# A change to a kernel

A Trainium2 kernel in raw Bass. Each change is traced through the code before it is run; then its result is given, and at the end why.

## The inputs

From the reference program:

~~~python
kernel_name = 'mk_hybrid_d1_jaxref_r8_a42d21'
~~~

The reference program's inputs, by name, type and shape:

~~~text
L0_attn_a_u: float32 [16, 256, 128]
L0_attn_a_W_in: float32 [548, 128]
L0_attn_a_conv_w: float32 [288, 1, 4]
L0_attn_a_conv_b: float32 [288]
L0_attn_a_dt_bias: float32 [4]
L0_attn_a_A_log: float32 [4]
L0_attn_a_D: float32 [4]
L0_attn_a_norm_w: float32 [256]
L0_attn_a_W_out: float32 [128, 256]
L0_attn_b_Win: float32 [512, 128]
L0_attn_b_A_log: float32 [256, 16]
L0_attn_b_WB: float32 [16, 128]
L0_attn_b_WC: float32 [16, 128]
L0_attn_b_Wdt: float32 [256, 128]
L0_attn_b_bdt: float32 [256]
L0_attn_b_dt_bias: float32 [256]
L0_attn_b_gamma: float32 [256]
L0_attn_b_beta: float32 [256]
L0_attn_b_Wout: float32 [128, 256]
L0_ffn_wqkv: float32 [2, 128, 1536]
L0_ffn_q_scale: float32 [2, 64]
L0_ffn_k_scale: float32 [2, 64]
L0_ffn_wo: float32 [2, 512, 128]
L0_ffn_ln_g: float32 [2, 128]
L0_ffn_ln_b: float32 [2, 128]
L0_ffn_w1: float32 [2, 128, 682]
L0_ffn_b1: float32 [2, 682]
L0_ffn_w2: float32 [2, 341, 128]
L0_ffn_b2: float32 [2, 128]
~~~

## The kernel

This version passes the check below. Parts that the changes do not touch are left out, as marked.

~~~python
import numpy as np
import concourse.bass as bass
from concourse import mybir
from contextlib import ExitStack
D, SEQ, BATCH = 128, 256, 16
NT = 2 * SEQ
PAIRS = BATCH // 2
NTOK = BATCH * SEQ
HEADS, DH, WINDOW, DEPTH = 8, 64, 64, 2
INNER = HEADS * DH
HID = 341
HID_TILES = [(0, 128), (128, 128), (256, HID - 256)]
DI = 256
NS = 16
# ... lines 15 to 29 left out
FIRST, N_FIRST = layout([
    ("ident", 128), ("mean128", 128), ("mean256", 128), ("ones", 128), ("le", 128), ("strict", 256),
# ... lines 32 to 35 left out
REST, N_REST = layout(
    [("rotary", 2 * 4 * DH)]
    + [(f"{name}{l}", n) for l in range(DEPTH) for name, n in LAYER]
    + [("b_win", 4 * 128), ("b_wbc", 32), ("b_wdt", 2 * 128), ("b_alog", 2 * NS), ("b_bdt", 2), ("b_dtb", 2),
       ("b_gamma", 2), ("b_beta", 2), ("b_wout", 2 * 128)])
BF, N_BF = layout([("ident16", 128), ("band", 384), ("causal", 384), ("sel", 32 * 128)])
def program(nc, x_in, first_in, rest_in, bf_in, out):
# ... lines 43 to 45 left out
    with ctx:
# ... lines 47 to 54 left out
        def F(name, a=0, b=None, p=128):
            at, n = FIRST[name]
            return first[0:p, at + a:at + (n if b is None else b)]
        def W(name, a=0, b=None, p0=0, p=128):
            at, n = REST[name]
            return rest[p0:p, at + a:at + (n if b is None else b)]
# ... lines 61 to 66 left out
        def shared(phase, shape):
            at = used.get(phase, 0)
            n = int(np.prod(shape[1:]))
            used[phase] = at + n
            assert used[phase] <= ARENA
            a = arena[0:shape[0], at:at + n]
            if len(shape) == 3:
                a = a.rearrange("p (a b) -> p a b", a=shape[1])
            if len(shape) == 4:
                a = a.rearrange("p (a b c) -> p a b c", a=shape[1], b=shape[2])
            return a
        psum = ctx.enter_context(nc.psum_tensor("psum", [128, 8, 512], f32))
        bank = [psum[:, k, :] for k in range(8)]
        STAT = bank[7]
        XC = sb("XC", [128, NT])
        CEN = sb("CEN", [128, NT])
        LSQ = sb("LSQ", [128, NT])
        LLOG = LRS = LSQ
        LRS2 = sb("LRS2", [128, NT])
        CEN2 = sb("CEN2", [128, NT])
        LSQ2 = sb("LSQ2", [128, NT])
# ... lines 88 to 95 left out
        def ln_pe(pe, n, src):
            pe.wait_ge(ln_in, n + 1)
            nc.tensor.matmul(STAT, F("mean128"), src, start=True, stop=True).then_inc(ln_mean, 1)
            pe.wait_ge(ln_sq, n + 1)
            nc.tensor.matmul(STAT, F("mean128"), LSQ[:, :], start=True, stop=True).then_inc(ln_var, 1)
        def ln_act(act, n):
# ... lines 102 to 104 left out
            nc.scalar.activation(LLOG[:, :], STAT, ACT.Ln, bias=eps_col[:, :]).then_inc(ln_log, 1)
            act.wait_ge(ln_log, n + 1)
            nc.scalar.activation(LRS[:, :], LLOG[:, :], ACT.Exp, scale=-0.5).then_inc(ln_rs, 1)
        def ln_dve(dve, n, src, dst):
            dve.wait_ge(ln_mean, n + 1)
            nc.vector.tensor_tensor(CEN[:, :], src, STAT, ALU.subtract).then_inc(ln_cen, 1)
            dve.wait_ge(ln_rs, n + 1)
            dve.wait_ge(ln_cen, n + 1)
            nc.vector.tensor_tensor(dst, pair(CEN), pair(LRS), ALU.mult).then_inc(ln_out, 1)
# ... lines 114 to 120 left out
        sg_bias = sb("sg_bias", [128, 2 * NS])
        th_bias = sb("th_bias", [128, 2 * NS])
# ... lines 123 to 134 left out
        XN = sb("XN", [128, 2, SEQ + CONV - 1])
        ZS = shared("ssd", [128, 2, NT])
        Y = shared("ssd", [128, 2, NT])
        YS = shared("ssd", [128, 2, NT])
        used["mamba"] = used["ssd"]
        XA = shared("ssd", [128, 2, NT])
        BA = shared("ssd", [NS, NT])
        CA = shared("ssd", [NS, NT])
# ... lines 143 to 145 left out
        LM = shared("ssd", [128, 2, 384])
        MM = shared("ssd", [128, 2, 384])
        XT = shared("ssd", [128, 4, DI])
# ... lines 149 to 173 left out
        R = shared("layers", [128, NTOK])
        QKT = [shared("layers", [128, 8, NT]) for _ in range(2)]
        VT = [shared("layers", [128, 4, INNER]) for _ in range(2)]
        OT = shared("layers", [128, 4, NT])
        HA = sb("HA", [128, NT])
        HF = sb("HF", [128, NT])
        HN = sb("HN", [128, NT])
        SQN = shared("layers", [128, 2, INNER])
        CQ = shared("layers", [128, 2, INNER])
# ... lines 183 to 190 left out
        PT = shared("layers", [128, 2, 384])
        GE = shared("layers", [128, 3, NT])
        S_BANK, P_BANK, O_BANK = (0, 1), 2, 4
        QK_BANK = (5, 6)
        V_BANK = bank[3]
        HID_BANK = ((V_BANK, STAT, V_BANK), (STAT, V_BANK, STAT))
# ... lines 197 to 201 left out
        f_ptp = sem("f_ptp")
        f_pta = sem("f_pta")
        f_ptd = sem("f_ptd")
        f_pv = sem("f_pv")
        f_oe = sem("f_oe")
        f_at = sem("f_at")
        f_r1 = sem("f_r1")
        f_g = sem("f_g")
        f_ge = sem("f_ge")
        f_a = sem("f_a")
        f_ga = sem("f_ga")
        f_ff = sem("f_ff")
        f_r2 = sem("f_r2")
        f_x = sem("f_x")
        f_h = sem("f_h")
        f_pj = sem("f_pj")
        f_sq = sem("f_sq")
        f_ss = sem("f_ss")
        f_sl = sem("f_sl")
        f_sr = sem("f_sr")
        f_sc = sem("f_sc")
        f_prod = sem("f_prod")
        f_rope = sem("f_rope")
        f_qk = sem("f_qk")
        f_xp = sem("f_xp")
        f_qkt = sem("f_qkt")
        f_vp = sem("f_vp")
        f_v = sem("f_v")
        class Norm:
            def __init__(self, tag):
                (self.ready, self.mean, self.cen, self.sq, self.var, self.log, self.rs, self.out) = (
                    sem(f"{tag}_{x}") for x in ("ready", "mean", "cen", "sq", "var", "log", "rs", "out"))
        inner, outer = Norm("fi"), Norm("fo")
        DEEP = 4
        XI = shared("mamba", [128, 2, NT])
        AV = shared("mamba", [128, 2, NT])
        WV = shared("mamba", [128, 2, NT])
        LV = shared("mamba", [128, 2, NT])
        PV = shared("mamba", [128, 2, NT])
        U = [shared("mamba", [128, 2, NT]) for _ in range(2)]
        LD = [shared("mamba", [128, 2, NT]) for _ in range(2)]
        BR = shared("mamba", [96, NT])
# ... lines 244 to 253 stand in the diff
        m_bb = sem("m_bb")
        m_bc = sem("m_bc")
        m_rg = sem("m_rg")
        m_ab = sem("m_ab")
        m_wu = sem("m_wu")
        m_vb = sem("m_vb")
        m_hs = sem("m_hs")
        m_pc = sem("m_pc")
        m_acc = sem("m_acc")
        m_in = sem("m_in")
        m_zp = sem("m_zp")
        m_zg = sem("m_zg")
        m_zs = sem("m_zs")
        m_vp = sem("m_vp")
        m_abs = sem("m_abs")
        m_exp = sem("m_exp")
        m_w = sem("m_w")
        m_lost = sem("m_lost")
        m_ln = sem("m_ln")
        m_max = sem("m_max")
        m_l1p = sem("m_l1p")
        m_dt = sem("m_dt")
        m_dc = sem("m_dc")
        m_ld = sem("m_ld")
        m_xp = sem("m_xp")
        m_xi = sem("m_xi")
        m_u = sem("m_u")
        m_bp = sem("m_bp")
        m_bs = sem("m_bs")
        m_bd = sem("m_bd")
        m_g = sem("m_g")
        m_mean = sem("m_mean")
        m_cen = sem("m_cen")
        m_sq = sem("m_sq")
        m_var = sem("m_var")
        m_log = sem("m_log")
        m_rs = sem("m_rs")
        m_n = sem("m_n")
        m_out = sem("m_out")
        m_x = sem("m_x")
        out_done = sem("out_done")
        block = ctx.enter_context(nc.Block())
        LN_A, LN_M = 0, PAIRS
        class Slot:
            def __init__(self, eng, ph, i, j, last=None):
                self.eng, self.ph, self.i, self.j = eng, ph, i, j
                last = j if last is None else last
                self.looped = not isinstance(i, int)
                self.post = 1 <= j and last <= SLOTS
                self.pre = -1 <= j and last <= SLOTS - 2
                self.outer = last + 2 < PAIRS
                self.last = last
            def has(self, m):
                return 0 <= self.j + m and self.last + m < SLOTS
            def side(self, m=0):
                return (self.j + m) % 2
            def layer(self, m):
                assert (self.j + m) // PAIRS == (self.last + m) // PAIRS
                return (self.j + m) // PAIRS
            def tokens(self, m):
                at = (self.j + m) % PAIRS * NT
                return bass.ds(self.i * (2 * NT) + at, NT) if self.looped else slice(at, at + NT)
            def wait(self, semaphore, per, n, slot=0):
                self.count(semaphore, 2 * per, per * (SLOTS * self.ph + self.j + slot) + n)
# ... lines 318 to 342 left out
        class Turn:
            def __init__(self, eng, i, j):
                self.eng, self.i, self.j = eng, i, j
                self.looped = not isinstance(i, int)
                self.states = 0 <= j < PAIRS
                self.before = 1 <= j
                self.after = j < PAIRS - 1
            def wait(self, semaphore, per, n, pair=0):
                const = per * (self.j + pair) + n
                if self.looped:
                    assert const > 0
                    self.eng.wait_ge(semaphore, self.i * (2 * per) + const)
                elif const > 0:
                    self.eng.wait_ge(semaphore, const)
            def tokens(self, m):
                at = (self.j + m) * NT
                return bass.ds(self.i * (2 * NT) + at, NT) if self.looped else slice(at, at + NT)
# ... lines 360 to 371 left out
        def _(sp_):
            sp_.dma_start(first[:, :], first_in).then_inc(in_first, 16)
            sp_.dma_start(X[:, :], x_in).then_inc(in_x, 16)
            sp_.dma_start(tabs16[:, :], bf_in).then_inc(in_first, 16)
            sp_.dma_start(rest[:, :], rest_in).then_inc(in_rest, 16)
            with sp_.Fori(0, PAIRS) as i:
                sp_.wait_ge(f_x, i + (PAIRS + 1))
                sp_.dma_start(out[:, bass.ds(i * NT, NT)], X[:, bass.ds(i * NT, NT)]).then_inc(out_done, 16)
            sp_.wait_ge(out_done, 16 * PAIRS)
        @block.gpsimd
        def _(pool):
            pool.wait_ge(in_first, 32)
            with pool.Fori(0, PAIRS) as i:
                pool.wait_ge(a_adt, i + 1)
                for q in range(8):
                    b, h = divmod(q, SSD_HEADS)
                    if q >= 2:
                        pool.wait_ge(a_seg, i * 8 + (q - 1))
                    a = adt[:, :].rearrange("p (b t h) -> p b t h", b=2, t=2)[:, b, :, h:h + 1]
                    nc.gpsimd.tensor_tensor(AM[:, q % 2, 0:2, :], F("strict").rearrange("p (t s) -> p t s", t=2),
                                            a.to_broadcast([128, 2, 128]), ALU.mult)
                    nc.gpsimd.tensor_tensor(AM[:, q % 2, 2, :], F("ones"), a[:, 1, :].to_broadcast([128, 128]),
                                            ALU.mult).then_inc(a_am, 1)
            def pool_slot(k):
                if k.outer:
                    if k.j > -2:
                        k.wait_pair(outer.cen, 1)
                    nc.gpsimd.tensor_copy(XC[:, :], X[:, k.tokens(2)]).then_inc(outer.ready, 1)
                if not k.pre:
                    return
                for n in range(8):
                    part = n % 2
                    k.wait(f_prod, 8, n + 1, slot=1)
                    nc.gpsimd.tensor_tensor(CQ[:, part, :], CQ[:, part, :], SQN[:, part, :], ALU.add).then_inc(f_rope, 1)
                    k.wait(f_rope, 8, n + 1, slot=1)
                    k.wait(f_sc, 8, n + 1, slot=1)
                    heads = CQ[:, part, :].rearrange("p (h d) -> p h d", d=DH)
                    nc.gpsimd.tensor_tensor(heads, heads, SC[:, part, :].unsqueeze(2).to_broadcast([128, HEADS, DH]),
                                            ALU.mult).then_inc(f_qk, 1)
            def layers_pool(ph):
                passes(pool, ph, pool_slot)
            pool.wait_ge(a_x, PAIRS)
            layers_pool(0)
            def pool_turn(t):
# ... lines 416 to 425 stand in the diff
                    if k == 23:
                        t.wait(m_ln, 1, 1, pair=1)
                        t.wait(m_lost, 1, 1, pair=1)
                        nc.gpsimd.tensor_tensor(LV[:, :, :], LV[:, :, :], AV[:, :, :], ALU.subtract).then_inc(m_l1p, 1)
                    if k == 25:
                        t.wait(m_l1p, 1, 1, pair=1)
                        t.wait(m_max, 2, 2, pair=1)
                        nc.gpsimd.tensor_tensor(LV[:, :, :], LV[:, :, :], PV[:, :, :], ALU.add).then_inc(m_dt, 1)
                    if k == 28:
                        t.wait(m_dt, 1, 1, pair=1)
                        t.wait(m_xi, 2, 2, pair=1)
                        t.wait(m_wu, STEPS, STEPS, pair=-1)
                        nc.gpsimd.tensor_tensor(U[(t.j + 1) % 2][:, :, :], LV[:, :, :], XI[:, :, :], ALU.mult).then_inc(m_u, 1)
            pairs(pool, pool_turn)
            pool.wait_ge(m_x, PAIRS)
            layers_pool(1)
        @block.tensor
        def _(pe):
            mm = nc.tensor.matmul
            pe.wait_ge(in_first, 32)
            pe.wait_ge(pre_a, 1)
            with pe.Fori(0, PAIRS) as i:
                ln_pe(pe, i + LN_A, XC[:, :])
                pe.wait_ge(ln_out, i + (LN_A + 1))
                for tt in range(4):
                    b, t = divmod(tt, 2)
                    last = mm(bank[5][:, 4 * tt:4 * tt + 4], XN[:, b, 3 + 128 * t:131 + 128 * t],
                              F("a_win", 544, 548), start=True, stop=True)
                last.then_inc(a_dt, 1)
                for k in range(2):
                    for c in range(CONV):
                        last = mm(bank[2 + k][:, :], convW[:, c, 128 * k:128 * k + 128], XN[:, :, c:c + SEQ],
                                  start=c == 0, stop=c == CONV - 1)
                    last.then_inc(a_z, 1)
                for k, dst in ((0, bank[4]), (1, bank[6])):
                    for c in range(CONV):
                        last = mm(dst[0:NS, :], convW[:, c, 256 + NS * k:256 + NS * (k + 1)], XN[:, :, c:c + SEQ],
                                  start=c == 0, stop=c == CONV - 1)
                    last.then_inc(a_z, 1)
                for k in range(2):
                    mm(bank[k][:, :], F("a_win", 128 * k, 128 * k + 128), XN[:, :, 3:3 + SEQ],
                       start=True, stop=True).then_inc(a_z, 1)
                pe.wait_ge(a_act, i * 6 + 4)
                for tt in range(4):
                    for k in range(2):
                        last = nc.tensor.transpose(bank[2 + tt // 2][:, 256 * (tt % 2) + 128 * k:256 * (tt % 2) + 128 * k + 128],
                                                   XA[:, k, 128 * tt:128 * tt + 128], F("ident"))
                    last.then_inc(a_xtp, 1)
                pe.wait_ge(a_act, i * 6 + 6)
                pe.wait_ge(a_xt, i * 4 + 4)
                def segsum(q):
# ... lines 477 to 481 left out
                    mm(seg[:, 0:128], AM[:, q % 2, 0, :], F("le"), start=False, stop=False)
                    mm(seg[:, 128:256], AM[:, q % 2, 0, :], F("ones"), start=False, stop=False)
                    mm(seg[:, 128:256], AM[:, q % 2, 2, :], F("le"), start=False, stop=False)
                    mm(seg[:, 256:384], AM[:, q % 2, 1, :], F("le"), start=False, stop=True).then_inc(a_seg, 1)
# ... lines 486 to 503 left out
                for k in range(2):
                    last = mm(STAT, F("mean256"), YS[:, k, :], start=k == 0, stop=k == 1)
                last.then_inc(a_ms, 1)
                pe.wait_ge(a_yn, i * 2 + 2)
                for k in range(2):
                    last = mm(STAT, F("a_wout", 128 * k, 128 * k + 128), Y[:, k, :], start=k == 0, stop=k == 1)
                last.then_inc(a_out, 1)
            pe.wait_ge(in_rest, 16)
            pe.wait_ge(a_x, PAIRS)
            for l in range(DEPTH):
                for g in range(2):
                    for m, (at, size) in enumerate(HID_TILES):
                        mm(bank[0][0:size, 8 * l + 3 * g + m:8 * l + 3 * g + m + 1],
                           W(f"w1{l}", HID * g + at, HID * g + at + size), W(f"lb{l}"), start=True, stop=True)
            for k in range(2):
                last = mm(bank[0][:, 16:17], W("b_wout", 128 * k, 128 * k + 128), W("b_beta", k, k + 1),
                          start=k == 0, stop=k == 1)
            last.then_inc(pre_ps, 1)
# ... lines 522 to 533 left out
            def flip(k, m, u):
                k.wait(f_p, 16, u + 1, slot=m)
                k.wait(f_pta if u % 2 else f_ptd, 8, (u + 1) // 2, slot=m)
                for c in range(3):
                    last = nc.tensor.transpose(bank[P_BANK][:, 128 * c:128 * c + 128],
                                               P[:, u % 2, 128 * c:128 * c + 128], F("ident"))
                last.then_inc(f_ptp, 1)
# ... lines 541 to 552 left out
            def out_projection(k, half):
# ... lines 554 to 558 left out
                for j in (2 * half, 2 * half + 1):
                    last = mm(STAT, W(f"wo{l}", 128 * j, 128 * j + 128), OT[:, j, :], start=j == 0, stop=j == 3)
                if half:
                    last.then_inc(f_at, 1)
            def inner_mean(k):
                k.wait(inner.ready, 1, 1, slot=-1)
                mm(STAT, F("mean128"), HF[:, :], start=True, stop=True).then_inc(inner.mean, 1)
            def inner_var(k):
                k.wait(inner.sq, 1, 1, slot=-1)
                mm(STAT, F("mean128"), LSQ[:, :], start=True, stop=True).then_inc(inner.var, 1)
            def hidden(k, half, m, done):
                at, size = HID_TILES[m]
                mm(HID_BANK[half][m][0:size, :], W(f"w1{k.layer(-1)}", half * HID + at, half * HID + at + size), HN[:, :],
                   start=True, stop=True).then_inc(done, 1)
            def gate_half(k, m):
                if m == 0:
                    k.wait(inner.out, 1, 1, slot=-1)
                elif m == 1:
# ... lines 577 to 589 left out
            def down_projection(k, m):
                size = HID_TILES[m][1]
                k.wait(f_ga, 3, max(m, 1) + 1, slot=-1)
                last = mm(STAT, W(f"w2{k.layer(-1)}", 128 * m, 128 * m + 128, p=size), GE[0:size, m, :],
                          start=m == 0, stop=m == 2)
                if m == 2:
                    last.then_inc(f_ff, 1)
            def outer_mean(k):
# ... lines 598 to 601 left out
                mm(STAT, F("mean128"), XC[:, :], start=True, stop=True).then_inc(outer.mean, 1)
            def outer_var(k):
                k.wait_pair(outer.sq, 2)
                mm(STAT, F("mean128"), LSQ2[:, :], start=True, stop=True).then_inc(outer.var, 1)
            def project(k, n):
# ... lines 607 to 610 left out
                mm(bank[QK_BANK[part]], HA[:, 128 * tt:128 * tt + 128],
                   W(f"wqkv{k.layer(1)}", INNER * part, INNER * part + INNER), start=True, stop=True).then_inc(f_pj, 1)
            def project_v(k, tt):
# ... lines 614 to 617 left out
                mm(V_BANK, HA[:, 128 * tt:128 * tt + 128], W(f"wqkv{k.layer(1)}", 2 * INNER, 3 * INNER),
                   start=True, stop=True).then_inc(f_vp, 1)
            def to_features(k, n):
                part = n % 2
                k.wait(f_qk, 8, n + 1, slot=1)
                for c in range(4):
                    last = nc.tensor.transpose(bank[QK_BANK[part]][:, 128 * c:128 * c + 128],
                                               CQ[:, part, 128 * c:128 * c + 128], F("ident"))
                last.then_inc(f_xp, 1)
            def pe_dense(k, h):
# ... lines 628 to 631 left out
                if k.post:
                    if h in (5, 6):
                        out_projection(k, h - 5)
                    elif h == 9:
                        inner_mean(k)
                    elif h == 13:
                        inner_var(k)
                    elif h == 17:
                        gate_half(k, 0)
                        gate_half(k, 1)
                    elif h == 18:
                        gate_half(k, 2)
                    elif h in (19, 20, 22):
                        other_half(k, (19, 20, 22).index(h))
                    elif h in (23, 24, 25):
                        down_projection(k, h - 23)
                if k.pre:
                    if item(h, 5) is not None:
                        to_features(k, item(h, 5))
                    if item(h, 0) is not None:
                        project(k, item(h, 0))
                    if h in (2, 8, 14, 27):
                        project_v(k, (2, 8, 14, 27).index(h))
            def pe_slot(k):
                for u in range(16):
                    if k.unit(u + 2):
                        scores(k, *k.unit(u + 2))
                    pe_dense(k, 2 * u)
                    if k.unit(u):
                        flip(k, *k.unit(u))
                    pe_dense(k, 2 * u + 1)
                    if k.unit(u - 1):
                        weigh(k, *k.unit(u - 1))
            def layers_pe(ph):
                passes(pe, ph, pe_slot)
            layers_pe(0)
            def spread(t, s, column, dst, done):
                mm(dst, T16("sel", 128 * column, 128 * column + 128, p=96), BS[t.j % 2][:, :],
                   start=True, stop=True).then_inc(done, 1)
            def spread_b(t, s):
                t.wait(m_vb, STEPS, 2 * s - 2)
                if s == 0:
                    t.wait(m_bs, 3, 3)
                spread(t, s, s, B_BANK[s % 2], m_bb)
# ... lines 676 to 700 stand in the diff
                else:
# ... lines 702 to 708 stand in the diff
                elif k == 14:
                    pe_wait_ln(t, ln_sq)
                    mm(SIDE, F("mean128"), LSQ[:, :], start=True, stop=True).then_inc(ln_var, 1)
                elif k == 18:
                    pe_wait_ln(t, ln_out)
                    t.wait(m_x, 1, 1, pair=-1)
                    for half, dst in enumerate((SIDE, STAT)):
                        mm(dst, W("b_wdt", 128 * half, 128 * half + 128), HN[:, :], start=True, stop=True).then_inc(m_vp, 1)
                elif k in (21, 22):
                    half = k - 21
                    t.wait(m_max, 2, half + 1, pair=1)
                    mm((SIDE, STAT)[half], W("b_win", 128 * half, 128 * half + 128), HN[:, :],
                       start=True, stop=True).then_inc(m_xp, 1)
                elif k == 24:
                    t.wait(m_xi, 2, 1, pair=1)
                    mm(SIDE[0:32, :], W("b_wbc"), HN[:, :], start=True, stop=True).then_inc(m_bp, 1)
            def pe_wait_ln(t, semaphore):
                t.wait(semaphore, 1, LN_M + 1, pair=1)
            def pe_turn(t):
                if t.states:
                    spread_b(t, 0)
                    spread_c(t, 0)
                    spread_b(t, 1)
# ... lines 732 to 740 stand in the diff
                    if t.before:
                        pe_ending(t, k)
                    if t.after:
                        pe_beginning(t, k)
                    if t.states:
# ... lines 746 to 752 stand in the diff
        def _(act):
            A = nc.scalar.activation
            EXP_LN = "natural_log_exp_and_others"
            nc.scalar.preload_act_table_set(EXP_LN)
            act.wait_ge(in_first, 32)
            A(a_exp[:, :], F("a_alog"), ACT.Exp).then_inc(pre_aexp, 1)
            act.wait_ge(pre_a, 1)
            with act.Fori(0, PAIRS) as i:
                nc.scalar.preload_act_table_set(EXP_LN)
                ln_act(act, i + LN_A)
                act.wait_ge(a_spd, i * 2 + 1)
                A(sp[:, 1, :], sp[:, 0, :], ACT.Abs).then_inc(a_sp, 1)
                act.wait_ge(a_sp, i * 3 + 1)
                A(sp[:, 2, :], sp[:, 1, :], ACT.Exp, scale=-1.0).then_inc(a_sp, 1)
                act.wait_ge(a_spd, i * 2 + 2)
                A(sp[:, 4, :], sp[:, 3, :], ACT.Ln).then_inc(a_sp, 1)
                for k in range(2):
                    act.wait_ge(a_z, i * 6 + (k + 1))
                    A(XA[:, k, :], bank[2 + k][:, :], ACT.Silu, bias=F("a_convb", k, k + 1)).then_inc(a_act, 1)
                for k, (dst, src) in enumerate(((BA, bank[4]), (CA, bank[6]))):
                    act.wait_ge(a_z, i * 6 + (k + 3))
                    A(dst[:, :], src[0:NS, :], ACT.Silu, bias=F("a_convb_bc", k, k + 1, p=NS)).then_inc(a_act, 1)
                for k in range(2):
                    act.wait_ge(a_z, i * 6 + (k + 5))
                    A(ZS[:, k, :], bank[k][:, :], ACT.Silu).then_inc(a_act, 1)
                nc.scalar.preload_act_table_set(EXP_LN)
                for q in range(8):
                    act.wait_ge(a_seg, i * 8 + (q + 1))
                    if q >= 2:
                        act.wait_ge(a_mm, i * 8 + (q - 1))
                    A(LM[:, q % 2, :], bank[q % 2][:, 0:384], ACT.Exp).then_inc(a_lm, 1)
                for k in range(2):
                    act.wait_ge(a_yg, i * 2 + (k + 1))
                    A(YS[:, k, :], Y[:, k, :], ACT.Square).then_inc(a_ysq, 1)
                act.wait_ge(a_ms, i + 1)
                A(LLOG[:, :], STAT, ACT.Ln, bias=eps_col[:, :]).then_inc(a_log, 1)
                act.wait_ge(a_log, i + 1)
                A(LRS[:, :], LLOG[:, :], ACT.Exp, scale=-0.5).then_inc(a_rs, 1)
            act.wait_ge(pre_b, 1)
            def exponentials(k, m, u):
                k.wait(f_nb, 16, u + 1, slot=m)
                k.wait(f_ptp, 16, u - 1, slot=m)
# ... lines 795 to 839 left out
            def act_dense(k, h):
# ... lines 841 to 846 left out
                if k.outer and h == 5:
                    inverse_root(outer, outer_at, STAT, LSQ2[:, :])
                if k.post and h == 12:
                    square_centred(inner, inner_at, CEN[:, :], LSQ[:, :])
                if k.post and h == 14:
                    inverse_root(inner, inner_at, STAT, LSQ[:, :])
# ... lines 853 to 878 left out
            def act_ending(t, k):
                if k == 7:
                    for half in range(2):
                        t.wait(m_cen, 2, half + 1, pair=-1)
                        A(YS[:, half, :], Y[:, half, :], ACT.Square).then_inc(m_sq, 1)
                elif k == 11:
                    nc.scalar.preload_act_table_set(EXP_LN)
                    t.wait(m_var, 1, 1, pair=-1)
                    A(LRS2[:, :], STAT, ACT.Ln, bias=eps_col[:, :]).then_inc(m_log, 1)
# ... lines 888 to 890 left out
            def act_beginning(t, k):
# ... lines 892 to 894 left out
                elif k == 17:
# ... lines 896 to 901 left out
                elif k == 21:
# ... lines 903 to 905 left out
                    for half in range(2):
                        t.wait(m_vp, 2, half + 1, pair=1)
                        A(AV[:, half, :], (SIDE, STAT)[half], ACT.Abs, bias=dt_bias_b[:, half:half + 1]).then_inc(m_abs, 1)
# ... lines 909 to 913 left out
                elif k in (24, 25):
                    half = k - 24
                    t.wait(m_xp, 2, half + 1, pair=1)
                    A(XI[:, half, :], (SIDE, STAT)[half], ACT.Copy).then_inc(m_xi, 1)
                elif k == 26:
                    t.wait(m_bp, 1, 1, pair=1)
                    t.wait(m_bc, NS, NS, pair=-1)
                    A(BS[(t.j + 1) % 2][0:32, :], SIDE[0:32, :], ACT.Copy).then_inc(m_bs, 1)
                elif k in (28, 30):
# ... lines 923 to 926 left out
                elif k == 31:
# ... lines 928 to 931 left out
            def act_turn(t):
                for k in range(STEPS):
                    if t.states:
                        c = NS * (k % 2) + k // 2
# ... lines 936 to 938 left out
                        t.wait(m_wu, STEPS, k + 1 - DEEP)
                        A(RG[:, k % DEEP, :], d, ACT.Sigmoid, bias=sg_bias[:, c:c + 1], scale=-1.0).then_inc(m_rg, 1)
                        t.wait(m_hs, 2 * STEPS, 2 * (k + 1 - DEEP))
                        A(AB[:, k % DEEP, :], d, ACT.Tanh, bias=th_bias[:, c:c + 1], scale=-0.5).then_inc(m_ab, 1)
                        if k in (6, 9):
                            half = k // 3 - 2
                            t.wait(m_zp, 2, half + 1)
                            t.wait(m_g, 2, 2, pair=-1)
# ... lines 947 to 955 left out
        def _(dve):
            v = nc.vector
            TT, TS, STT = v.tensor_tensor, v.tensor_scalar, v.scalar_tensor_tensor
# ... lines 959 to 967 left out
            for c in range(CONV):
                last = TT(convW[:, c, :], F("a_win", 256, 544), F("a_convw", 288 * c, 288 * c + 288), ALU.mult)
            for k in range(2):
                last = TS(F("a_wout", 128 * k, 128 * k + 128), F("a_wout", 128 * k, 128 * k + 128),
                          F("a_normw", k, k + 1), None, ALU.mult)
            last.then_inc(pre_a, 1)
            dve.wait_ge(in_x, 16)
            dve.wait_ge(pre_a, 1)
            with dve.Fori(0, PAIRS) as i:
                xs = X[:, bass.ds(i * NT, NT)]
# ... lines 978 to 981 left out
                TT(sp[:, 0, :], bank[5][:, 0:16], F("a_dtb"), ALU.add).then_inc(a_spd, 1)
# ... lines 983 to 990 left out
                TT(sp[:, 5, :], sp[:, 5, :], sp[:, 6, :], ALU.add)
                TT(sp[:, 4, :], sp[:, 4, :], sp[:, 6, :], ALU.add).then_inc(a_adt1, 1)
                dve.wait_ge(a_adt1, i * 7 + 3)
                v.reciprocal(sp[:, 7, :], sp[:, 5, :])
                TT(sp[:, 4, :], sp[:, 4, :], sp[:, 2, :], ALU.mult).then_inc(a_adt1, 1)
                dve.wait_ge(a_adt1, i * 7 + 4)
                TT(sp[:, 4, :], sp[:, 4, :], sp[:, 7, :], ALU.mult).then_inc(a_adt1, 1)
# ... lines 998 to 1000 left out
                STT(adt[:, :], sp[:, 8, :], -1.0, a_exp[:, :], ALU.mult, ALU.mult).then_inc(a_adt, 1)
                v.tensor_copy(sp[:, 9, :], sp[:, 8, :]).then_inc(a_adt1, 1)
                dve.wait_ge(a_adt1, i * 7 + 7)
                for tt in range(4):
                    dve.wait_ge(a_xtp, i * 4 + (2 * (tt // 2) + 2))
                    TT(XT[:, tt, :].rearrange("p (h d) -> p h d", h=SSD_HEADS),
                       bank[2 + tt // 2][:, 256 * (tt % 2):256 * (tt % 2) + 256].rearrange("p (h d) -> p h d", h=SSD_HEADS),
                       sp[:, 9, 4 * tt:4 * tt + 4].unsqueeze(2).to_broadcast([128, SSD_HEADS, DH]), ALU.mult).then_inc(a_xt, 1)
                dve.wait_ge(a_cb, i * 2 + 2)
                for q in range(8):
# ... lines 1011 to 1013 left out
                    TT(MM[:, q % 2, :], LM[:, q % 2, :], bank[4 + 2 * (q // 4)][:, 0:384], ALU.mult).then_inc(a_mm, 1)
                dve.wait_ge(a_y, i * 8 + 8)
                for k in range(2):
                    STT(Y[:, k, :], XA[:, k, :], F("a_d", k, k + 1), bank[2 + k][:, :], ALU.mult, ALU.add).then_inc(a_yd, 1)
                for k in range(2):
                    dve.wait_ge(a_yd, i * 2 + (k + 1))
                    TT(Y[:, k, :], Y[:, k, :], ZS[:, k, :], ALU.mult).then_inc(a_yg, 1)
                dve.wait_ge(a_rs, i + 1)
                for k in range(2):
                    dve.wait_ge(a_yg, i * 2 + (k + 1))
                    TT(Y[:, k, :], Y[:, k, :], LRS[:, :], ALU.mult).then_inc(a_yn, 1)
                dve.wait_ge(a_out, i + 1)
                TT(xs, xs, STAT, ALU.add).then_inc(a_x, 1)
            dve.wait_ge(in_rest, 16)
            dve.wait_ge(pre_ps, 1)
            for l in range(DEPTH):
                for g in range(2):
                    for m, (at, size) in enumerate(HID_TILES):
                        c = 3 * g + m
                        TT(b1f[0:size, l, c:c + 1], bank[0][0:size, 8 * l + c:8 * l + c + 1],
                           W(f"b1{l}", c, c + 1, p=size), ALU.add)
                TS(W(f"w1{l}"), W(f"w1{l}"), W(f"lg{l}"), None, ALU.mult)
                for t in range(2):
                    TT(tab[:, l, t, :, :].rearrange("p a d -> p (a d)"), W("rotary", 4 * DH * t, 4 * DH * t + 4 * DH),
                       W(f"qks{l}"), ALU.mult)
            v.tensor_copy(out_bias_b[:, :], bank[0][:, 16:17])
            for k in range(2):
                TS(W("b_wout", 128 * k, 128 * k + 128), W("b_wout", 128 * k, 128 * k + 128), W("b_gamma", k, k + 1),
                   None, ALU.mult)
            TT(dt_bias_b[:, :], W("b_bdt"), W("b_dtb"), ALU.add)
            TS(sg_bias[:, :], W("b_alog"), -1.0, float(np.log(2.0)), ALU.mult, ALU.add)
            TS(th_bias[:, :], W("b_alog"), -0.5, float(0.5 * np.log(2.0)), ALU.mult, ALU.add).then_inc(pre_b, 1)
            dve.wait_ge(pre_b, 1)
            dve.wait_ge(a_x, PAIRS)
            def shifted(src, dst, done):
                TS(dst[0:64, :], src[0:64, :], 1.0, None, ALU.mult)
                TS(dst[64:128, :].rearrange("p (b t) -> p b t", b=2)[:, :, 1:],
                   src[64:128, :].rearrange("p (b t) -> p b t", b=2)[:, :, 0:SEQ - 1], 1.0, None, ALU.mult).then_inc(done, 1)
# ... lines 1052 to 1056 left out
            def probabilities(k, m, u):
# ... lines 1058 to 1060 left out
                TS(P[:, u % 2, 64:256], P[:, u % 2, 64:256], RC[:, u % 2, 0:1], None, ALU.mult)
                TS(P[:, u % 2, 256:384], P[:, u % 2, 256:384], RC[:, u % 2, 1:2], None, ALU.mult).then_inc(f_p, 1)
# ... lines 1063 to 1066 left out
            def after_attention(k):
                r = R[:, k.tokens(-1)]
                k.wait(f_at, 1, 1, slot=-1)
                TT(r, r, STAT, ALU.add).then_inc(f_r1, 1)
                k.wait(f_r1, 1, 1, slot=-1)
                shifted(r, HF, inner.ready)
            def centre(norm, wait, src, mean, dst):
                wait(norm.mean)
                TT(dst, src, mean, ALU.subtract).then_inc(norm.cen, 1)
            def normalise(norm, wait, centred, root, dst):
                wait(norm.rs)
                wait(norm.cen)
                TT(dst, centred, root, ALU.mult).then_inc(norm.out, 1)
            def gated(k, m):
                size = HID_TILES[m][1]
                k.wait(f_a, 3, m + 1, slot=-1)
                STT(GE[0:size, m, :], HID_BANK[0][m][0:size, :], b1f[0:size, k.layer(-1), m:m + 1],
                    GE[0:size, m, :], ALU.add, ALU.mult).then_inc(f_ga, 1)
            def after_feed_forward(k):
                r = R[:, k.tokens(-1)]
                k.wait(f_ff, 1, 1, slot=-1)
                STT(r, STAT, W(f"b2{k.layer(-1)}"), r, ALU.add, ALU.add).then_inc(f_r2, 1)
                if k.layer(-1) == DEPTH - 1:
                    k.wait(f_r2, 1, 1, slot=-1)
                    xs = X[:, k.tokens(-1)]
                    TT(xs, xs, r, ALU.add).then_inc(f_x, 1)
# ... lines 1093 to 1100 left out
            def products(k, n):
# ... lines 1102 to 1107 left out
                TT(CQ[:, part, :].rearrange("p (h d) -> p h d", h=HEADS), bank[QK_BANK[part]].rearrange("p (h d) -> p h d", h=HEADS),
                   t[:, part, :].unsqueeze(1).to_broadcast([128, HEADS, DH]), ALU.mult)
                y = SQN[:, part, :].rearrange("p (h r d) -> p h r d", h=HEADS, r=2)
                for r in range(2):
                    sin = t[:, 2 + part, 32 * r:32 * r + 32].unsqueeze(1).to_broadcast([128, HEADS, 32])
                    last = TT(y[:, :, r, :], x[:, :, 1 - r, :], sin, ALU.mult)
                last.then_inc(f_prod, 1)
# ... lines 1115 to 1122 left out
            def dve_dense(k, h):
                def inner_at(semaphore):
                    k.wait(semaphore, 1, 1, slot=-1)
                def outer_at(semaphore):
                    k.wait_pair(semaphore, 2)
                if k.pre and h == 0:
                    begin_slot(k)
                if k.outer and h == 2:
                    centre(outer, outer_at, XC[:, :], STAT, CEN2[:, :])
                if k.outer and h == 7:
                    normalise(outer, outer_at, CEN2[:, :], LSQ2[:, :], R[:, k.tokens(2)])
                if k.post:
                    if h == 7:
                        after_attention(k)
                    elif h == 11:
                        centre(inner, inner_at, HF[:, :], STAT, CEN[:, :])
                    elif h == 16:
                        normalise(inner, inner_at, CEN[:, :], LSQ[:, :], HN[:, :])
                    elif h in (21, 22, 23):
                        gated(k, h - 21)
                    elif h == 27:
                        after_feed_forward(k)
                if k.pre:
                    if item(h, 2) is not None:
                        sums(k, item(h, 2))
                        products(k, item(h, 2))
                    if item(h, 4) is not None:
                        clipped(k, item(h, 4))
            def dve_slot(k):
                for u in range(16):
                    if k.unit(u + 2):
                        maxima(k, *k.unit(u + 2))
                    dve_dense(k, 2 * u)
                    if k.unit(u + 1):
                        probabilities(k, *k.unit(u + 1))
                    dve_dense(k, 2 * u + 1)
                    if u % 2 and k.unit(u):
                        flipped_dve(k, *k.unit(u))
            def layers_dve(ph):
                passes(dve, ph, dve_slot)
            layers_dve(0)
            dve.wait_ge(f_x, PAIRS)
            def times_b(t, k):
                if k % 2 == 0:
# ... lines 1167 to 1173 stand in the diff
                t.wait(m_pc, STEPS, k - 1)
                for b in range(2):
                    cols = slice(SEQ * b, SEQ * b + SEQ)
                    v.tensor_tensor_scan(HS[:, k % 2, cols], AB[:, k % DEEP, cols], VB[:, k % 2, cols], 0.0,
                                         ALU.mult, ALU.add).then_inc(m_hs, 1)
            def times_c(t, k):
# ... lines 1180 to 1187 stand in the diff
                    t.wait(m_zs, 2, k + 1, pair=-1)
                    TT(Y[:, k, :], ZS[:, k, :], ACC_BANK[k], ALU.mult).then_inc(m_g, 1)
                elif k in (3, 4):
                    half = k - 3
                    t.wait(m_mean, 1, 1, pair=-1)
                    t.wait(m_g, 2, half + 1, pair=-1)
                    TT(Y[:, half, :], Y[:, half, :], STAT, ALU.subtract).then_inc(m_cen, 1)
                elif k in (9, 10):
                    half = k - 9
# ... lines 1197 to 1203 stand in the diff
            def silu(t, half):
                t.wait(m_zg, 2, half + 1)
                TT(ZS[:, half, :], ZS[:, half, :], SIDE, ALU.mult).then_inc(m_zs, 1)
            def dve_beginning(t, k):
                if k == 7:
                    t.wait(ln_cen, 1, LN_M + 1)
                    TS(XC[:, :], X[:, t.tokens(1)], 1.0, None, ALU.mult).then_inc(m_in, 1)
                elif k == 12:
                    t.wait(ln_mean, 1, LN_M + 1, pair=1)
                    t.wait(m_in, 1, 1, pair=1)
                    TT(CEN[:, :], XC[:, :], SIDE, ALU.subtract).then_inc(ln_cen, 1)
                elif k == 16:
                    t.wait(ln_rs, 1, LN_M + 1, pair=1)
                    t.wait(ln_cen, 1, LN_M + 1, pair=1)
                    t.wait(m_bp, 1, 1)
                    t.wait(m_zp, 2, 2)
                    TT(HN[:, :], CEN[:, :], LRS[:, :], ALU.mult).then_inc(ln_out, 1)
                elif k == 19:
                    t.wait(m_exp, 1, 1, pair=1)
                    t.wait(m_ld, 1, 1)
                    TS(WV[:, :, :], AV[:, :, :], 1.0, None, ALU.add).then_inc(m_w, 1)
                elif k == 20:
                    for half in range(2):
                        TS(PV[:, half, :], (SIDE, STAT)[half], dt_bias_b[:, half:half + 1], 0.0,
                           ALU.add, ALU.max).then_inc(m_max, 1)
                elif k == 21:
                    t.wait(m_w, 1, 1, pair=1)
                    STT(AV[:, :, :], WV[:, :, :], -1.0, AV[:, :, :], ALU.add, ALU.subtract).then_inc(m_lost, 1)
                elif k in (25, 27):
                    part = (k - 25) // 2
                    bs = BS[(t.j + 1) % 2]
                    t.wait(m_bs, 3, part + 1, pair=1)
                    if part:
                        t.wait(m_bd, 2, 1, pair=1)
                    TT(BR[32 * part + 32:32 * part + 64, :], BR[32:64, :] if part else SIDE[0:32, :],
                       bs[32 * part:32 * part + 32, :], ALU.subtract).then_inc(m_bd, 1)
                elif k == 28:
                    t.wait(m_dt, 1, 1, pair=1)
                    t.wait(m_ln, 1, 1, pair=1)
                    TS(WV[:, :, :], LV[:, :, :], 1e-19, None, ALU.max).then_inc(m_dc, 1)
            def dve_turn(t):
                if t.states:
                    times_b(t, 0)
                    times_b(t, 1)
                    states(t, 0)
                for k in range(STEPS + 1):
                    if t.states:
                        if k >= 1:
                            times_c(t, k - 1)
                        if k + 2 < STEPS:
                            times_b(t, k + 2)
                        if k + 1 < STEPS:
                            states(t, k + 1)
                    if t.before:
                        dve_ending(t, k)
                    if t.states and k in (4, 7):
# ... lines 1260 to 1265 left out
def shape_tables():
# ... lines 1267 to 1270 left out
    half = np.arange(0, DH, 2, dtype=np.float32)
# ... lines 1272 to 1282 left out
    f = {"ident": np.eye(128, dtype=np.float32), "mean128": one / 128, "mean256": one / 256, "ones": one,
# ... lines 1284 to 1304 left out
def kernel(**inputs):
# ... lines 1306 to 1316 left out
    f.update({
        "a_win": A["W_in"].T, "a_convw": np.tile(A["conv_w"][:, 0, :].T.reshape(1, -1), (128, 1)),
        "a_convb": cols(A["conv_b"][:256, None], 2), "a_convb_bc": A["conv_b"][256:].reshape(2, NS).T,
# ... lines 1320 to 1333 left out
    r.update({
        "b_win": B["Win"].T, "b_wbc": np.concatenate([B["WB"], B["WC"]]).T, "b_wdt": B["Wdt"].T,
        "b_alog": cols(B["A_log"], 2), "b_bdt": cols(B["bdt"][:, None], 2), "b_dtb": cols(B["dt_bias"][:, None], 2),
        "b_gamma": cols(B["gamma"][:, None], 2), "b_beta": cols(B["beta"][:, None], 2), "b_wout": cols(B["Wout"].T, 2)})
# ... lines 1338 to 1346 left out
~~~

## The check

Each version is built for the chip and then run in the instruction-level simulator with its race detector on. The run must end, and the outputs must be finite and agree with the reference within bounds. A version can fail by a data race, a semaphore race, a deadlock, NaN or inf, wrong values, a read of memory that it has not written, or a refusal by the build. The simulator fills memory that was never written with NaN and refuses most reads of bytes that still belong to an earlier tile. The race detector takes semaphore waits and drains, with what follows from them, as order. Queue order serves between TensorE's matmuls and transposes, except in the row-tile case below; on another engine it does not order a compute instruction's write after an earlier compute instruction's read, whatever the distance. It also counts as data races, when nothing orders them, two engines on one PSUM bank and 32-partition quadrant, reads included; two matmuls from different row tiles of one tiling mode into one bank and quadrant; and two Pool instructions in which different Q7 cores both read or both write the same 16 partitions, the cores being counted from each operand's start partition. A wait on an engine's compute instruction covers its earlier compute instructions. Most reads of SBUF or PSUM bytes last written under another tensor's name are refused, padding included.

## Change 1, to the kernel above

~~~diff
--- before.py
+++ after.py
@@ -244,10 +244,10 @@
         BS = [sb(f"BS{k}", [96, NT], bf16) for k in range(2)]
         RG = shared("mamba", [128, DEEP, NT])
         AB = shared("mamba", [128, DEEP, NT])
-        WU = shared("mamba", [128, 2, NT])
+        WU = shared("mamba", [128, DEEP, NT])
         VB = shared("mamba", [128, 2, NT])
         HS = shared("mamba", [128, 2, NT])
-        PC = shared("mamba", [128, 2, NT])
+        PC = shared("mamba", [128, DEEP, NT])
         B_BANK, C_BANK, ACC_BANK = (bank[0], bank[2]), (bank[1], bank[3]), (bank[4], bank[5])
         SIDE = bank[6]
         STEPS = 2 * NS
@@ -416,10 +416,10 @@
                 for k in range(STEPS):
                     if t.states:
                         t.wait(m_rg, STEPS, k + 1)
-                        t.wait(m_vb, STEPS, k - 1)
+                        t.wait(m_vb, STEPS, k + 1 - DEEP)
                         if k == 0:
                             t.wait(m_u, 1, 1)
-                        nc.gpsimd.tensor_tensor(WU[:, k % 2, :], RG[:, k % DEEP, :], U[t.j % 2][:, k % 2, :],
+                        nc.gpsimd.tensor_tensor(WU[:, k % DEEP, :], RG[:, k % DEEP, :], U[t.j % 2][:, k % 2, :],
                                                 ALU.mult).then_inc(m_wu, 1)
                     if not t.after:
                         continue
@@ -676,25 +676,24 @@
             def spread_c(t, s):
                 t.wait(m_pc, STEPS, 2 * s - 2)
                 spread(t, s, NS + s, C_BANK[s % 2], m_bc)
-            def statistic(t, source, done):
-                for k in range(2):
-                    last = mm(STAT, F("mean256"), source[:, k, :], start=k == 0, stop=k == 1)
-                last.then_inc(done, 1)
+            def half_sum(k, weight, source, done):
+                last = mm(STAT, weight(k), source[:, k, :], start=k == 0, stop=k == 1)
+                if k:
+                    last.then_inc(done, 1)
             def pe_ending(t, k):
-                if k == 1:
-                    t.wait(m_g, 2, 2, pair=-1)
-                    if t.states:
+                if k in (1, 2):
+                    t.wait(m_g, 2, k, pair=-1)
+                    if t.states and k == 1:
                         t.wait(m_max, 2, 2)
                         t.wait(m_xi, 2, 2)
-                    statistic(t, Y, m_mean)
-                elif k == 6:
-                    t.wait(m_sq, 2, 2, pair=-1)
-                    statistic(t, YS, m_var)
-                elif k == 11:
-                    t.wait(m_n, 2, 2, pair=-1)
-                    for half in range(2):
-                        last = mm(STAT, W("b_wout", 128 * half, 128 * half + 128), Y[:, half, :], start=half == 0, stop=half == 1)
-                    last.then_inc(m_out, 1)
+                    half_sum(k - 1, lambda half: F("mean256"), Y, m_mean)
+                elif k in (6, 7):
+                    t.wait(m_sq, 2, k - 5, pair=-1)
+                    t.wait(m_cen, 2, 2, pair=-1)
+                    half_sum(k - 6, lambda half: F("mean256"), YS, m_var)
+                elif k in (11, 12):
+                    t.wait(m_n, 2, k - 10, pair=-1)
+                    half_sum(k - 11, lambda half: W("b_wout", 128 * half, 128 * half + 128), Y, m_out)
             def project_z(t, half):
                 if half == 0:
                     t.wait(m_bd, 2, 1)
@@ -702,7 +701,7 @@
                     t.wait(m_zs, 2, 1)
                 mm(SIDE, W("b_win", 256 + 128 * half, 384 + 128 * half), HN[:, :], start=True, stop=True).then_inc(m_zp, 1)
             def pe_beginning(t, k):
-                if k == 11:
+                if k == 10:
                     t.wait(m_in, 1, 1, pair=1)
                     t.wait(m_zs, 2, 2)
                     mm(SIDE, F("mean128"), XC[:, :], start=True, stop=True).then_inc(ln_mean, 1)
@@ -732,9 +731,9 @@
                     spread_c(t, 1)
                 for k in range(STEPS):
                     if t.states:
+                        if k % 2 == 0 and k // 2 + 2 < NS:
+                            spread_b(t, k // 2 + 2)
                         if k % 2 == 0 and 2 <= k < STEPS - 2:
-                            spread_b(t, k // 2 + 1)
-                        if k % 2 and 2 <= k < STEPS - 2:
                             spread_c(t, k // 2 + 1)
                         if k in (2, 5):
                             project_z(t, k // 3)
@@ -746,7 +745,7 @@
                         t.wait(m_pc, STEPS, k + 1)
                         if k < 2:
                             t.wait(m_g, 2, k + 1, pair=-1)
-                        mm(ACC_BANK[k % 2], F("ident"), PC[:, k % 2, :], start=k < 2, stop=k >= STEPS - 2).then_inc(m_acc, 1)
+                        mm(ACC_BANK[k % 2], F("ident"), PC[:, k % DEEP, :], start=k < 2, stop=k >= STEPS - 2).then_inc(m_acc, 1)
             pairs(pe, pe_turn)
             layers_pe(1)
         @block.scalar
@@ -1167,7 +1166,7 @@
                     t.wait(m_bb, NS, k // 2 + 1)
                 t.wait(m_wu, STEPS, k + 1)
                 t.wait(m_hs, 2 * STEPS, 2 * k - 2)
-                TT(VB[:, k % 2, :], WU[:, k % 2, :], B_BANK[k // 2 % 2], ALU.mult).then_inc(m_vb, 1)
+                TT(VB[:, k % 2, :], WU[:, k % DEEP, :], B_BANK[k // 2 % 2], ALU.mult).then_inc(m_vb, 1)
             def states(t, k):
                 t.wait(m_vb, STEPS, k + 1)
                 t.wait(m_ab, STEPS, k + 1)
@@ -1180,8 +1179,8 @@
                 if k % 2 == 0:
                     t.wait(m_bc, NS, k // 2 + 1)
                 t.wait(m_hs, 2 * STEPS, 2 * k + 2)
-                t.wait(m_acc, STEPS, k - 1)
-                TT(PC[:, k % 2, :], HS[:, k % 2, :], C_BANK[k // 2 % 2], ALU.mult).then_inc(m_pc, 1)
+                t.wait(m_acc, STEPS, k + 1 - DEEP)
+                TT(PC[:, k % DEEP, :], HS[:, k % 2, :], C_BANK[k // 2 % 2], ALU.mult).then_inc(m_pc, 1)
             def dve_ending(t, k):
                 if k in (0, 1):
                     t.wait(m_acc, STEPS, STEPS - 1 + k, pair=-1)
@@ -1197,7 +1196,7 @@
                     t.wait(m_rs, 1, 1, pair=-1)
                     t.wait(m_cen, 2, half + 1, pair=-1)
                     TT(Y[:, half, :], Y[:, half, :], LRS2[:, :], ALU.mult).then_inc(m_n, 1)
-                elif k == 13:
+                elif k == 15:
                     xs = X[:, t.tokens(-1)]
                     t.wait(m_out, 1, 1, pair=-1)
                     STT(xs, STAT, out_bias_b[:, :], xs, ALU.add, ALU.add).then_inc(m_x, 1)
~~~

### Trace

1. The hunks in order.
 - WU and PC grow from [128,2,NT] to [128,DEEP,NT], with DEEP 4, in the arena.
 - Pool: WU is indexed k % DEEP, and its m_vb wait becomes k-3.
 - PE: `statistic` becomes `half_sum`, with the STAT sums split over steps 1/2, 6/7 and 11/12.
 - PE: ln_mean moves from step 11 to step 10.
 - PE: spread_b runs one s earlier, and spread_c moves from odd to even steps.
 - PE: the accumulating matmul reads PC[k % DEEP].
 - DVE: times_b reads WU[k % DEEP]; times_c writes PC[k % DEEP] with m_acc wait k-3.
 - DVE: the residual add moves from ending step 13 to step 15.

2. Space. "mamba" starts after ZS, Y and YS: 3072 elements. XI, AV, WV, LV, PV add 5120; U and LD 4096; BR 512; RG and AB 4096; WU 2048, VB 1024, HS 1024, PC 2048. The total is 23040, against 20992 before. ARENA is not printed. The printed "layers" buffers already need R 4096 + QKT 8192 + VT 4096 + OT 2048 + SQN 1024 + CQ 1024 + PT 768 + GE 1536 = 22784, so ARENA is at least that. Whether the 256 missing elements are there depends on the ARENA line, which is left out. No printed line refuses the size, though this stays a small open risk.

3. WU ring. Does Pool overwrite a slot still being read? At k=4 slot 0 was read by times_b(0), and the wait is m_vb >= 1, which is that read. At k=31 slot 3 was last used by step 27, and the wait is 28. At k=0 of turn j the wait is 32j-3, the completion of step 28 of the turn before. `TT(VB[:, k % 2, :], WU[:, k % DEEP, :]` waits m_wu k+1, so the write precedes the read. Pool writes whole [128, NT] slots from partition 0, so its cores keep their own partitions.

4. Does `assert const > 0` break in a looped turn? At k=0 const is 32j-3, positive for j >= 1. Act's printed `t.wait(m_wu, STEPS, k + 1 - DEEP)` forms the same value in the same turns. The new per-2 waits with pair=-1 give at least 2(j-1)+1, also positive there.

5. PC ring. times_c(4) writes slot 0 after m_acc >= 1, which is matmul 0's read. times_c(31) waits m_acc 28, the read by step 27. PE reads PC[k % DEEP] after `t.wait(m_pc, STEPS, k + 1)`. HS keeps two slots, and `t.wait(m_pc, STEPS, k - 1)` in `states` protects them unchanged. The accumulators are still read only after m_acc 31 and 32 of the earlier pair, so nothing leaned on the tighter wait there.

6. Spread coverage. spread_b: the prologue gives s=0 and 1; k=0 gives 2, k=2 gives 3, k=26 gives 15, and k=28 fails `k // 2 + 2 < NS`. spread_c: k=2 gives 2, k=28 gives 15. Both count 16 per turn, so m_bb and m_bc keep their meaning.

7. Banks. Does an early spread_b hit a bank under a DVE read? At step k, s=k/2+2 targets B_BANK[(k/2) % 2], last read by times_b(k) and times_b(k+1). The wait is 2s-2 = k+2, exactly both. DVE may then be reading for k+2 and k+3, in the other bank. spread_c waits m_pc k, covering times_c(k-2) and (k-1); times_c(k) uses the other C bank. BS reuse: Act waits m_bc NS of the earlier pair; c15 at k=28 follows b15 at k=26, and the Trainium skill (TensorE page) states that matmuls start and complete in program order.

8. Can the earlier spread deadlock? At k=0 it wants m_vb 2: times_b(0) and (1) stand at the head of DVE's turn and need b0 and WU 0 and 1, none of which needs PE step 0. At a middle k=10 it wants m_vb 12, times_b(11), in DVE iteration 9; the preceding matmul already waited m_pc 10, which is times_c(9) in iteration 10. So the wait is already met.

9. First split sum. Step 1 waits m_g 1 and reads Y half 0; step 2 waits m_g 2 and reads half 1. Could STAT still have readers? DVE's m_g 1 follows the earlier turn's STAT reads by DVE, and m_max 2 and m_xi 2 stand at k == 1 as before. Between the halves PE writes at most banks 1, 2 and 5 and SIDE (project_z at k=2), never STAT, so the zero region keeps its bits. m_mean comes only with the second half, and DVE's subtraction waits for it.

10. Second sum. m_sq 1 implies only m_cen 1, so DVE might still read STAT for half 1 when PE writes at step 6. The new `t.wait(m_cen, 2, 2, pair=-1)` holds PE until both subtractions finish. Act squares both halves in its step 7, needing RG(7) (m_wu 4) and m_hs 8, long reached. m_var now arrives at PE step 7; its consumer at Act step 11 feeds DVE iteration 9. PE reaches step 7 after m_pc 7, at the start of DVE iteration 7, so no cycle forms.

11. Third sum. Step 11 waits m_n 1; that follows m_rs, which follows Act's Ln read of STAT. Half 1 waits m_n 2. DVE's second scaling touches Y half 1 and LRS2, not STAT. m_out is incremented at step 12; DVE takes it in iteration 15. The next STAT writer, step 18, has `t.wait(m_x, 1, 1, pair=-1)`. Y's next rewrite follows DVE's own m_out wait.

12. ln_mean at step 10 waits m_in (DVE iteration 7) and m_zs 2 (silu in iteration 7). The latter also follows Act's m_zg, so SIDE has no readers left. DVE reads SIDE at iteration 12 after ln_mean; step 14 waits ln_sq. In turn -1 the m_zs count is 0 and skipped, as the const rule allows.

13. Phase change. The new PC range 20992 to 23040 overlies later "layers" buffers. Before the Mamba part DVE waits f_x, which follows f_ff and so PE's GE reads. Afterwards, DVE has waited m_acc 32 of the last pair before issuing m_x, and Pool waits m_x; the printed layers chain starts from those.

14. Weighing: no printed access lacks an ordering line. The riskiest new one is STAT written at step 6 after only one square, closed by the m_cen 2 wait. What remains is the arena bound of step 2, which printed lines do not violate. The forecast is a pass.

Verdict before the run: it passes the check (chance of passing: 88 in 100).

### Result

The version passed the check.

## Why change 1 passed

A near version failed with a data race:

~~~text
PsumBankConflict: PSUM bank conflict (core 0): PE WRITE(psum) and the earlier DVE READ(psum) both use PSUM bank 7, partitions 0-31, and nothing orders them: the earlier instruction is DVE instruction #3474 and engine PE is only synchronized with DVE instructions through #3473.
Prior Instruction I-21363 : DVE TensorTensor wait:S[m_g]>=16 out=[dt.float32@arena_set+1536:[[24832, 128], [1, 512]]] in=[dt.float32@arena_set+1536:[[24832, 128], [1, 512]], dt.float32@psum_set+3584:[[4096, 128], [1, 512]]] op=AluOpType.subtract  update:S[m_cen]++1
[cut]
~~~

From that version to this one:

~~~diff
--- before.py
+++ after.py
@@ -690,4 +690,5 @@
                 elif k in (6, 7):
                     t.wait(m_sq, 2, k - 5, pair=-1)
+                    t.wait(m_cen, 2, 2, pair=-1)
                     half_sum(k - 6, lambda half: F("mean256"), YS, m_var)
                 elif k in (11, 12):
~~~

The riskiest place is the split variance sum. Without the added line, PE at step 6 waits only for `t.wait(m_sq, 2, k - 5, pair=-1)`, the first square, and Act's first square needs only the first `m_cen`. DVE's second `TT(Y[:, half, :], Y[:, half, :], STAT, ALU.subtract)` may still be reading STAT when PE writes it. The added `t.wait(m_cen, 2, 2, pair=-1)` makes PE wait for both subtractions.

The near version lacks only that line. Its message names a DVE subtract on bank 7, waiting `m_g` >= 16 with output at arena offset 1536. ZS takes 1024 elements, so this is Y half 1, and 2(j-1)+2 = 16 gives j = 8, the last turn. The printed part of the message does not name the PE write, but the one added line stands before the `m_var` half-sum, and at step 7 `m_sq` 2 already implies `m_cen` 2, so the write is the first `m_var` half-sum, at step 6. PE was synchronized through #3473, one short of the read, #3474.

In turns with states, the matmul of step 5 has already waited `m_pc` 6. That is `times_c(5)` in DVE iteration 6, after the subtraction of iteration 4. Turn 8 has no states, so only the new line orders the pair.

The rule, from the check's statement and the message, is that two engines on one PSUM bank and quadrant need an order, reads included. The Trainium skill's PSUM page says the chip raises an error there.

The trace in hindsight. The forecast was right. Step 10 decided it: it named the exact hazard, that `m_sq` 1 implies only `m_cen` 1, and the line that closes it. It did not notice that this line is decisive only in turn 8, where `m_pc` no longer orders PE behind DVE.

The doubt left open in step 2 is settled: the message's row length of 24832 for the arena exceeds the 23040 elements recounted for "mamba", and the version built and ran. Step 12 leaned on the left-out `m_zg` lines, and step 13 on layers code partly left out.

To carry over. When a PSUM sum is split so that its first half waits for only the first of two producers, check that the other half's reader of the same bank is also waited for. Check the last pipeline turn separately, where the waits of the main loop body are gone.
